# A change to a kernel

A Trainium2 kernel in raw Bass. Each change is traced through the code before it is run; then its result is given, and at the end why.

## The inputs

The reference program's inputs, by name, type and shape:

~~~text
x: float32 [100000, 64]
src: int32 [25000]
dst: int32 [25000]
edge_attr_3: float32 [25000, 3]
edge_weight: float32 [25000]
L0_gnn_w_proj: float32 [4, 64, 64]
L0_gnn_radial_score: float32 [4, 64]
L0_gnn_tangential_score: float32 [4, 64]
L0_gnn_radial_distance_scale: float32 []
L0_gnn_w_out: float32 [64, 64]
L1_gnn_nb_W: float32 [3, 64, 64]
L1_gnn_nb_b: float32 [3, 64]
L1_gnn_self_W: float32 [3, 64, 64]
L1_gnn_self_b: float32 [3, 64]
L1_gnn_att1_W: float32 [3, 128, 64]
L1_gnn_att1_b: float32 [3, 64]
L1_gnn_att2_W: float32 [3, 64, 1]
L1_gnn_att2_b: float32 [3, 1]
~~~

## The kernel

This version passes the check below. Parts that the changes do not touch are left out, as marked.

~~~python
from contextlib import ExitStack
import numpy as np
import concourse.bass as bass
from concourse import mybir
F32 = mybir.dt.float32
BF16 = mybir.dt.bfloat16
I32 = mybir.dt.int32
ALU = mybir.AluOpType
ACT = mybir.ActivationFunctionType
AX = mybir.AxisListType
ds = bass.ds
P = 128
N, F = 100000, 64
E = 25000
HEADS, LAYERS = 4, 3
H8 = 2 * HEADS
# ... lines 17 to 20 left out
T = 200
HT = T // 2
SLOTS = T * TE
C = 4
# ... lines 25 to 31 stand in the diff
PAIRS_IN = 2 * 16 * T // RING
ROWS_IN = PAIRS_IN + 16 * T // RING
FIRST = 10
# ... lines 35 to 41 left out
T1 = 196
# ... lines 43 to 46 left out
LOW = -1.0e38
HUGE = 3.4028234663852886e38
HC = 8
KC = T // HC
SCAN = KC * TE
RW = 8
# ... lines 53 to 58 stand in the diff
    ctx = ExitStack()
    with ctx:
        def sb(name, shape, dt=F32):
            return ctx.enter_context(nc.sbuf_tensor(name, shape, dt))
# ... lines 63 to 66 left out
        def at(ap, offset, pattern):
            return bass.AP(tensor=ap.tensor, offset=offset, ap=pattern)
        key_d = dram("keys", (2, SORT))
        e_d = dram("edge_rows", (E, ROWF))
# ... lines 71 to 73 left out
        flag_d = dram("tile_flags", (2, 2, T))
        pos_d = dram("position_of", (N, 1))
        x1_d = dram("x_after_layer0", (N, F))
        xt_d = [dram(f"layer_rows{l}", (SL1, F)) for l in range(2)]
        base_d = dram("base_rows", (NC1, P, C * F))
        row_d = dram("row_of_far_degree", (1, SL1), BF16)
# ... lines 80 to 95 stand in the diff
        EI = b1[:, 2048:2560].bitcast(I32)
        T1t, T2t = b1[:, 2560:3072], b1[:, 3072:3584]
        SG = b1[:, 4352:4368]
        PI = b1[:, 4368:4369].bitcast(I32)
        PB = b1[:, 4369:4376].bitcast(I32)
# ... lines 101 to 120 left out
        SMB = b2[0:RB1, 4100:4228].bitcast(BF16)
        PIX = [b2[0:RB1, 4300 + k * RB1:4300 + (k + 1) * RB1] for k in range(2)]
        PADT = b1[0:1, 9700:9828]
        INIT = b1[0:100, 10000:11000]
        node = [sb("node0", [P, T])]
# ... lines 126 to 133 stand in the diff
        XC = sb("XC", [P, 2, C, 2, F])
        SQ = sb("SQ", [P, 2, C, 2, F])
        VS = sb("VS", [P, 2, C, F])
        TS = sb("TS", [P, 2, C, F])
        stat = sb("stat", [P, 2, 3, 2 * C])
# ... lines 139 to 149 stand in the diff
        BT = den[:, 3200:4000].rearrange("p (t h) -> p t h", h=HEADS)
        NB = [den[:, k * 512:(k + 1) * 512].rearrange("p (t e) -> p t e", e=P) for k in range(2)]
        STg = [den[:, 2048 + k * 512:2560 + k * 512].rearrange("p (t e) -> p t e", e=P) for k in range(2)]
        IDS = den[0:64, 0:SCAN + 2]
        SQn = den[0:64, 0:SCAN]
# ... lines 155 to 159 left out
        crow = den[0:1, 4000:4400]
        carr = den[0:1, 4400:4800]
        FLS = den[0:F, 4000:4400].rearrange("f (t k) -> f t k", k=2)
# ... lines 163 to 169 stand in the diff
        bBuf = [tuple(regs[:, 6400 + (3 * k + i) * 512:6400 + (3 * k + i + 1) * 512].rearrange("p (r f) -> p r f", f=F) for i in range(3))
                for k in range(2)]
        TAB = regs[:, 9500:9884].bitcast(BF16).rearrange("p (k j) -> p k j", k=3)
# ... lines 173 to 190 left out
        X2 = den[0:1, 4240:4242]
        SUM = [G[:, b, 0:2].rearrange("p c d f -> p (c d) f") for b in range(2)]
        link, linkR, full, A1, A2r = [sb(n_, [1, RB1]) for n_ in ("link", "linkR", "full", "both_full", "both_fullR")]
        CR2 = sb("CR2", [1, 2])
# ... lines 195 to 202 stand in the diff
        perm_i = [perm0, VAL1[:, :].bitcast(I32)]
        posv = VAL0[:, :]
# ... lines 205 to 214 stand in the diff
        bias3 = sb("bias3", [P, LAYERS])
        rscale = sb("rscale", [P, 1])
        wT = b1[0:F, 11100:11100 + 512]
        ident = sb("ident", [P, P])
        eps_c = sb("eps_c", [P, 1])
        bank = [ctx.enter_context(nc.psum_tensor(f"bank{i}", [P, 512], F32)) for i in range(8)]
        s = {}
        def signal(name):
            if name not in s:
                s[name] = sem(name)
            return s[name]
        def pipelined(eng, stages, n=NCH):
# ... lines 227 to 240 left out
        def staged(n, stages):
            for i in range(n + max(lag for lag, _ in stages)):
                for lag, fn in stages:
                    if 0 <= i - lag < n:
                        fn(i - lag)
# ... lines 246 to 255 left out
        def tiles(c, shift=0):
            return slice(c * C + shift, c * C + shift + C) if isinstance(c, int) else ds(c * C + shift, C)
        def one(c, k):
            return slice(c * C + k, c * C + k + 1) if isinstance(c, int) else ds(c * C + k, 1)
        def bc(ap, n):
            return ap.unsqueeze(len(ap.shape)).broadcast_to([*ap.shape, n])
        ctx.enter_context(nc.allow_non_contiguous_dma(reason="columns of flags, biases and ends of tiles"))
        block = ctx.enter_context(nc.Block())
        def dense_rows(ap, c):
            if isinstance(c, int):
                return ap[0:P * RW * DCH, :].rearrange("(p c r) f -> c p r f", c=DCH, r=RW)[c]
            return ap[0:P * RW * DCH, :].rearrange("(p c r) f -> c p r f", c=DCH, r=RW)[ds(c, 1)].rearrange("o p r f -> (o p) r f")
# ... lines 268 to 291 stand in the diff
                                   dstat[0:n, k, 2].unsqueeze(2).broadcast_to([n, RW, F]), ALU.max, ALU.mult)
# ... lines 293 to 361 stand in the diff
                    b = c % 2
                    if c >= 2:
                        sp.wait_ge(signal(f"dl_out{b}"), 16 * (c // 2))
# ... lines 365 to 375 stand in the diff
            flat = lambda t_: t_[:, b].rearrange("p c d f -> p (c d) f")
            v.tensor_reduce(stat[:, b, 0], rows, AX.X, ALU.add)
            v.drain()
            v.scalar_tensor_tensor(flat(XC), bc(stat[:, b, 0], F), -1.0 / F, rows, ALU.mult, ALU.add).then_inc(signal(f"{tag}_cen"), 1)
            if c:
# ... lines 381 to 387 stand in the diff
            v.scalar_tensor_tensor(flat(XC), flat(XC), 0.0, bc(stat[:, b, 2], F), ALU.max, ALU.mult)
            v.drain()
        def norm_act(s_, tag, c, b, dtag, buf):
            if c:
                dense_root(s_, dtag, c - 1, 1 - b, P, buf)
            s_.wait_ge(signal(f"{tag}_cen"), c + 1)
            s_.activation(SQ[:, b], XC[:, b], ACT.Square).then_inc(signal(f"{tag}_sq"), 1)
            s_.wait_ge(signal(f"{tag}_var"), c + 1)
            s_.activation(stat[:, b, 2], stat[:, b, 1], ACT.Sqrt, bias=eps_c[:, :], scale=1.0 / F).then_inc(signal(f"{tag}_std"), 1)
            dense_square(s_, dtag, c, b, P, buf)
        def pair_need(c):
            return (32 * C) * (c // RING + 1)
        def first_in(k, n_=FIRST):
            return PAIRS_IN + (16 * C) * len(range(k, n_, RING))
        def rows_need(q):
            return first_in(q % RING) + (16 * GRP) * (q // RING + 1)
        def pairs(ap):
            return ap.rearrange("p c f -> p (c f)")
        def build_S_sp(sp, tag, o):
            def step(c, b, j):
# ... lines 408 to 410 left out
                src = node_d[o:o + 1, off:off + 512] if isinstance(c, int) else node_d[o:o + 1, ds(off, 512)]
                sp.dma_start(NB[b].rearrange("p t e -> p (t e)"), src.broadcast_to([P, 512])).then_inc(signal(f"{tag}_ids{b}"), 16)
            pipelined(sp, [(0, step)])
        def build_S_dve(v, tag, o):
            def step(c, b, j):
                v.wait_ge(signal(f"{tag}_ids{b}"), (j + 1) * 16)
                v.tensor_tensor(S[:, tiles(c), :], NB[b], bc(node[o][:, tiles(c)], P), ALU.is_equal).then_inc(signal(f"{tag}_made{b}"), 1)
            pipelined(v, [(0, step)])
            v.drain()
# ... lines 420 to 426 stand in the diff
            v.tensor_tensor(AB[:, 0:m], nl[:, 0:m], fu[:, 1:T], ALU.mult)
            v.tensor_tensor(BF_[:, 0:m], nl[:, 0:m], FLS[:, 0:m, 1], ALU.mult)
            v.tensor_tensor(BB[:, 0:m], nl[:, 0:m], FLS[:, 1:T, 0], ALU.mult)
# ... lines 430 to 441 left out
        def carry_sp(sp, tag, big, i=0):
            sp.wait_ge(signal(f"{tag}_carry"), 2 * i + 2)
            for q in range(4):
                sp.dma_start(big[CARRY + q // 2:CARRY + q // 2 + 1, (q % 2) * HT:(q % 2 + 1) * HT, :], CT[:, q, :]).then_inc(signal(f"{tag}_carried"), 16)
        def L0_sp(sp):
            for h in range(H8):
                rows = slice(h * HC, (h + 1) * HC)
                sp.dma_start(IDS[rows, 1:SCAN + 1].rearrange("c (k e) -> c k e", k=KC),
                             at(node_d, 128, [[KC * 128, HC], [128, KC], [1, TE]])).then_inc(signal("scan_ids"), 16)
                sp.dma_start(IDS[rows, 0:1], at(node_d, TE - 1, [[KC * 128, HC], [1, 1]])).then_inc(signal("scan_ids"), 16)
                sp.dma_start(IDS[rows, SCAN + 1:SCAN + 2], at(node_d, 128 + KC * 128, [[KC * 128, HC], [1, 1]])).then_inc(signal("scan_ids"), 16)
            for n_ in range(2):
                sp.wait_ge(signal("ends_up"), n_ + 1)
# ... lines 455 to 461 stand in the diff
        def L0_pool(g, top):
            def step(c, b, j):
                g.wait_ge(signal("n_rows"), c + 1)
                g.sem_inc(signal("turn"), 1)
# ... lines 466 to 469 left out
            for b in range(2):
                g.wait_ge(signal(f"n_out{b}"), 16 * C * (NCH // 2))
# ... lines 472 to 478 left out
        def row_carry(v, n_, is_max):
# ... lines 480 to 485 left out
            first = LOW if is_max else 0.0
# ... lines 487 to 504 left out
            v.tensor_tensor_scan(O[:, 1:64, 0], A_[:, 0:m], B_[:, 0:m], first, op0, op1)
            v.tensor_tensor_scan(O[:, 0:m, 1][:, ::-1], A2_[:, 0:m][:, ::-1], B2_[:, 0:m][:, ::-1], first, op0, op1)
            v.drain().then_inc(signal("carry_row"), 1)
# ... lines 508 to 530 stand in the diff
            v.drain()
            v.tensor_scalar(NEG, SAME, -1.0, -LOW, ALU.add, ALU.mult)
# ... lines 533 to 542 left out
            v.tensor_tensor(SL, SL, SQn, ALU.subtract).then_inc(signal("sm_sub"), 1)
# ... lines 544 to 570 left out
            def weigh(c, b, j):
                if not early(c):
                    v.wait_ge(signal("m_tp"), c - 1)
                v.tensor_tensor(Zs[b], big1[:, tiles(c), :].unsqueeze(2).broadcast_to([P, C, HEADS, F]),
                                bc(BT[:, tiles(c), :], F), ALU.mult).then_inc(signal("m_z"), 1)
            pipelined(v, [(0, weigh)])
            v.wait_ge(signal("flags"), 16)
# ... lines 578 to 586 left out
            def renew(c, b, j):
# ... lines 588 to 590 left out
                v.tensor_tensor(G[:, b, :, 0, :], bank[4 + b][:, 0:C * F].rearrange("p (c f) -> p c f", f=F), big2[:, tiles(c), :], ALU.add)
                v.tensor_copy(idx_s[:, b, :], scat_i[0][:, tiles(c)])
                v.drain().then_inc(signal("n_rows"), 1)
            pipelined(v, [(0, guard), (2, renew)])
# ... lines 595 to 616 stand in the diff
                s_.wait_ge(signal("sm_t"), q + 1)
                s_.activation(SLk[:, 4 * q:4 * q + n_, :], bank[q % 2][0:64, 0:n_ * P].rearrange("q (k e) -> q k e", e=P)[:, :, 0:TE], ACT.Copy).then_inc(signal("sm_in"), 1)
            s_.wait_ge(signal("sm_sub"), 1)
            s_.activation(SL, SL, ACT.Exp).then_inc(signal("sm_exp"), 1)
            def out_t(c, b, j):
                s_.wait_ge(signal("m_tp"), c + 1)
                s_.activation(ZTs[b][:, 0:512], bank[2 * b][:, :], ACT.Copy)
                s_.activation(ZTs[b][:, 512:1024], bank[2 * b + 1][:, :], ACT.Copy).then_inc(signal("m_ev"), 1)
            def out_v(c, b, j):
                s_.wait_ge(signal("m_mm"), c + 1)
                s_.activation(pairs(VS[:, b]), bank[4 + b][:, 0:C * F], ACT.Copy, scale=1.0 / HEADS).then_inc(signal("m_v"), 1)
                s_.activation(big1[:, tiles(c), :], bank[4 + b][:, 0:C * F].rearrange("p (c f) -> p c f", f=F), ACT.Copy, scale=1.0 / HEADS)
            pipelined(s_, [(0, out_t), (1, out_v), (2, lambda c, b, j: ends_act(s_, "m", c, b, j))])
            def widen(c, b, j):
                if not early(c):
                    s_.wait_ge(signal("n_sum"), c - 1)
                    s_.sem_inc(signal("turn"), 1)
                s_.activation(STg[b], S[:, tiles(c), :], ACT.Copy).then_inc(signal("n_st"), 1)
            def out_g(c, b, j):
                s_.wait_ge(signal("n_tp"), c + 1)
                s_.activation(pairs(TS[:, b]), bank[2 + b][:, 0:C * F], ACT.Copy).then_inc(signal("n_gt"), 1)
            s_.wait_ge(signal("m_carry_t"), 1)
            pipelined(s_, [(0, widen), (1, out_g)])
        def ends_act(s_, tag, c, b, j, base=0):
            s_.wait_ge(signal(f"{tag}_fl"), c + (base + 1))
            s_.sem_inc(signal("turn"), 1)
            s_.activation(FLS[:, tiles(c), :], bank[6 + b][0:F, 0:2 * C].rearrange("f (c k) -> f c k", k=2), ACT.Copy).then_inc(signal(f"{tag}_fl_c"), 1)
        def ends_pe(pe, tag, ready, c, b, j, base=0, base2=0):
# ... lines 645 to 647 left out
            pe.sem_inc(signal("turn"), 1)
            for k in range(C):
# ... lines 650 to 675 stand in the diff
                    pe.wait_ge(signal("sm_in"), q - 1)
                ins = pe.transpose(bank[q % 2][0:64, (k % 4) * P:(k % 4 + 1) * P], LGP[:, k * 64:(k + 1) * 64], ident[:, :])
                if k % 4 == 3 or k == KC - 1:
# ... lines 679 to 730 left out
        def ahead(g, use, order, issue):
            for i, c in enumerate(order):
                landed = signal(f"ring{i % RING}")
# ... lines 734 to 781 left out
        def L1_sp(sp):
            sp.wait_ge(signal("x1_fixed"), 1)
            sp.wait_ge(signal("flags1"), 32)
            for h in range(2):
                sp.dma_start(sameB[h * F:(h + 1) * F, 0:SL1 // 2], at(same_d, h * (SL1 // 2), [[0, F], [1, SL1 // 2]])).then_inc(signal("same_in"), 16)
            sp.dma_start(crossB[:, :], at(cross_d, 0, [[0, P], [1, 1]])).then_inc(signal("same_in"), 16)
            sp.wait_ge(signal("weights1_clear"), 1)
            for r in range(2):
                half = slice(r * F, (r + 1) * F)
                for k in range(2):
# ... lines 792 to 798 stand in the diff
                if c < DB:
                    b = c % 2
                    if c >= 2:
                        sp.wait_ge(signal(f"dl_out{b}"), 16 * (c // 2 + LOOP_B[2]))
                    sp.dma_start(bBuf[b][0], dense_rows(x1_d, c + DA)).then_inc(signal(f"dl_in{b}"), 16)
                if c:
                    e, b = c - 1, (c - 1) % 2
                    if e < NC1:
                        sp.wait_ge(signal("h_base"), e + 1)
                        sp.dma_start(base_d[e], VS[:, b].rearrange("p k f -> p (k f)")).then_inc(signal(f"h_stored{b}"), 16)
                    sp.wait_ge(signal("dl_done"), e + LOOP_B[1] + 1)
                    sp.dma_start(dense_rows(out, e + DA), bBuf[b][0]).then_inc(signal(f"dl_out{b}"), 16)
# ... lines 811 to 813 left out
            for l in range(LAYERS):
                def spread(c, l=l):
# ... lines 816 to 818 left out
                    sp.dma_start(RB[b], row_d[:, C * P * c:C * P * (c + 1)].broadcast_to([P, C * P])).then_inc(signal(f"o_ids{b}"), 16)
                def store(c, l=l):
                    sp.wait_ge(signal("q_out"), l * NC1 + c + 1)
                    sp.dma_start(sums_of(xt_d[l], c), TS[:, c % 2]).then_inc(signal(f"q_stored{c % 2}"), 16)
                def load(c):
                    b = c % 3
                    if c >= 3:
                        sp.wait_ge(signal("q2_fin"), c - 2)
                    sp.dma_start(LR[b][0].rearrange("p k f -> p (k f)"), base_d[c]).then_inc(signal(f"q2_ld{b}"), 16)
                    for n_ in range(2):
                        sp.dma_start(LR[b][1 + n_], sums_of(xt_d[n_], c)).then_inc(signal(f"q2_ld{b}"), 16)
# ... lines 830 to 834 left out
                else:
                    for b in range(2):
                        sp.wait_ge(signal(f"h_stored{b}"), 16 * len(range(b, NC1, 2)))
                    staged(NC1, [(0, spread), (2, load)])
        def L1_dve(v):
            v.wait_ge(signal("x1_fixed"), 1)
            v.memset(wb, 0.0)
# ... lines 842 to 850 stand in the diff
            v.tensor_scalar(QI[1], QI[0], 8, None, ALU.logical_shift_right)
# ... lines 852 to 866 left out
            for c in range(NC1):
# ... lines 868 to 875 left out
                v.tensor_tensor(VS[:, b].rearrange("p k f -> p (k f)"), flat8(G, b)[:, 0:256], flat8(XC, b)[:, 0:256], ALU.add).then_inc(signal("h_base"), 1)
                v.drain().then_inc(signal("h_xc"), 1)
# ... lines 878 to 884 stand in the diff
                v.wait_ge(signal(f"dl_out{b}"), 16 * DB)
# ... lines 886 to 951 left out
        def aggregate_dve(v, l):
# ... lines 953 to 957 left out
            def select(c):
# ... lines 959 to 969 left out
                v.tensor_tensor(by_pair(Z[b]), by_pair(far[:, C * c:C * c + C, :]), bc(VAL1[:, C * c:C * c + C].rearrange("p (h q) -> p q h", h=2), F), ALU.mult).then_inc(signal("z_done"), 1)
# ... lines 971 to 981 left out
            def final(c):
# ... lines 983 to 989 left out
                v.drain()
# ... lines 991 to 997 stand in the diff
                    c, b = order[i], i % 2
                    if l == 0:
                        norm_act(s_, "h", c, b, LOOP_B, bBuf)
                        s_.wait_ge(signal("h_xc"), c + 1)
                        s_.activation(far[:, C * c:C * c + C, :].rearrange("p k f -> p (k f)"), flat8(XC, b)[:, 256:512], ACT.Copy).then_inc(signal("h_cc"), 1)
# ... lines 1003 to 1005 left out
                    s_.activation(FT[b], bank[b][:, 256:512], ACT.Copy).then_inc(signal("h_e1"), 1)
                def e2(i, l=l):
# ... lines 1008 to 1010 left out
                    s_.activation(F12[b][:, 256:512], bank[2 + b][:, 256:512], ACT.Relu, bias=bias1[:, 1, l:l + 1]).then_inc(signal("h_e2"), 1)
                def e3(i, l=l):
# ... lines 1013 to 1016 left out
                    s_.activation(HH[b], bank[4 + b][:, 0:256], ACT.Relu, bias=bias2[:, l:l + 1]).then_inc(signal("h_e3"), 1)
# ... lines 1018 to 1027 left out
                def rows(c, l=l):
# ... lines 1029 to 1035 left out
        def L1_pe(pe):
# ... lines 1037 to 1041 left out
            for l in range(LAYERS):
                order = order_of(l)
                def turn(i, l=l, order=order):
                    c, b = order[i], i % 2
                    if l or i >= 2:
                        pe.wait_ge(signal("h_e1"), l * NC1 + i - 1)
                    if l == 0:
                        pe.wait_ge(signal("h_xc"), c + 1)
                        for q in range(4):
                            ins = pe.transpose(bank[b][:, q * P:(q + 1) * P], flat8(XC, b)[:, q * P:(q + 1) * P], ident[:, :])
                    else:
                        pe.wait_ge(signal(f"ring{i % RING}"), ring_need(USE_POS + l, i))
                        for q in range(2):
                            ins = pe.transpose(bank[b][:, (2 + q) * P:(3 + q) * P], far[:, C * c + 2 * q:C * c + 2 * q + 2, :].rearrange("p h f -> p (h f)"), ident[:, :])
                    ins.then_inc(signal("h_t"), 1)
# ... lines 1057 to 1123 left out
        def _(sp):
# ... lines 1125 to 1135 left out
            for r in range(2):
# ... lines 1137 to 1143 left out
                sp.dma_start(rsT[:, r * HEADS:(r + 1) * HEADS], a[("L0_gnn_radial_score", "L0_gnn_tangential_score")[r]].rearrange("h f -> f h"), allow_slow_non_contiguous=True).then_inc(wi, 16)
            sp.dma_start(bias3[:, :], at(a["L1_gnn_att2_b"], 0, [[0, P], [1, LAYERS]])).then_inc(wi, 16)
            sp.dma_start(rscale[:, :], at(a["L0_gnn_radial_distance_scale"], 0, [[0, P], [1, 1]])).then_inc(wi, 16)
# ... lines 1147 to 1154 left out
            sp.dma_start(TR[:, 0:254].rearrange("r (h j) -> r h j", h=2).bitcast(F32),
                         at(key_d, 0, [[TE, HT], [HT * TE, 2], [1, 127]])).then_inc(signal("keys_back"), 16)
            sp.dma_start(TR[:, 254:512].bitcast(F32), at(key_d, SORT - 1, [[256, HT], [1, 258]])).then_inc(signal("keys_back"), 16)
            sp.wait_ge(signal("decoded"), 1)
            sp.dma_start(at(node_d, 128, [[128, HT], [HT * 128, 2], [1, 128]]), NTt[:, 0:2, :]).then_inc(signal("nodes_out"), 16)
            for k, t_ in enumerate((NLt, FUt)):
                sp.dma_start(at(flag_d, k * T, [[1, HT], [HT, 2]]), t_[:, 0:2], allow_slow_non_contiguous=True).then_inc(signal("nodes_out"), 16)
            for off in (0, 128 + T * 128):
# ... lines 1163 to 1176 stand in the diff
            v.memset(tiny_c[:, :], 1e-6)
            v.memset(A2[:, :], 0.0)
# ... lines 1179 to 1181 left out
            v.memset(Et, 0.0).then_inc(signal("pads_set"), 1)
# ... lines 1183 to 1219 left out
            turns = 0
# ... lines 1221 to 1312 left out
            flags = [bank[5][0:1, 200 + k * RB1:200 + (k + 1) * RB1] for k in range(3)]
# ... lines 1314 to 1322 left out
            v.tensor_tensor(A1[:, 0:RB1 - 1], link[:, 1:RB1], full[:, 0:RB1 - 1], ALU.mult)
            v.memset(A2r[:, :], 0.0)
# ... lines 1325 to 1336 stand in the diff
        def _(s_):
# ... lines 1338 to 1344 stand in the diff
        def _(pe):
            pe.wait_ge(signal("iotas"), 1)
            pe.wait_ge(signal("weights_in"), 16 * 16)
            for h in range(HEADS):
                ins = pe.transpose(bank[6][0:F, h * P:(h + 1) * P], wp4[:, h, :], ident[:, :])
            ins.then_inc(signal("scores_t"), 1)
            pe.wait_ge(signal("scores_c"), 1)
# ... lines 1352 to 1354 left out
            for turn in range(1, 8):
                src = (KA, KB)[end_side[7 + turn - 1]]
                pe.wait_ge(signal("turn_in"), 2 * turn - 1)
# ... lines 1358 to 1360 left out
                src = (KA, KB)[mid_side[turn - 1]]
                pe.wait_ge(signal("turn_in"), 2 * turn)
# ... lines 1363 to 1385 left out
        def _(g):
# ... lines 1387 to 1406 left out
            for c in range(NCH):
                landed = signal(f"ring{c % RING}")
# ... lines 1409 to 1415 stand in the diff
                                             bass.IndirectOffsetOnAxis(ap=by_e[d][:, c * C + k:c * C + k + 1], axis=0),
                                             bounds_check=top, oob_is_err=False).then_inc(landed, 16)
            g.wait_ge(signal("indices_ready"), 1)
            g.wait_ge(signal("tables_out"), 16 * 3)
            def fetch_dst(c0, c1):
                for c in range(c0, c1):
                    landed = signal(f"ring{c % RING}")
                    if c - c0 >= RING:
                        g.wait_ge(landed, first_in(c % RING, c - RING + 1) if c0 == 0 else ring_need(USE_DST, c - RING))
                    for u in range(C * c, C * c + C):
                        g.indirect_dma_start(farf[:, u:u + 1], None, dstf_d, bass.IndirectOffsetOnAxis(ap=perm_i[1][:, u:u + 1], axis=0),
                                             bounds_check=top, oob_is_err=False).then_inc(landed, 16)
            for k in range(RING):
                g.wait_ge(signal(f"ring{k}"), PAIRS_IN)
            fetch_dst(0, FIRST)
            for k in range(RING):
# ... lines 1432 to 1439 stand in the diff
                    g.wait_ge(landed, rows_need(q - RING))
                for t in range(q * GRP, (q + 1) * GRP):
                    g.indirect_dma_start(big[:, t, :], None, e_d, bass.IndirectOffsetOnAxis(ap=perm0[:, t:t + 1], axis=0),
                                         bounds_check=top, oob_is_err=False).then_inc(landed, 16)
            for k in range(RING):
                g.wait_ge(signal(f"ring{k}"), first_in(k) + 16 * T // RING)
# ... lines 1446 to 1473 left out
~~~

## The check

Each version is built for the chip and then run in the instruction-level simulator with its race detector on. The run must end, and the outputs must be finite and agree with the reference within bounds. A version can fail by a data race, a semaphore race, a deadlock, NaN or inf, wrong values, a read of memory that it has not written, or a refusal by the build. The simulator fills memory that was never written with NaN and refuses most reads of bytes that still belong to an earlier tile. The race detector takes semaphore waits and drains, with what follows from them, as order. Queue order serves between TensorE's matmuls and transposes, except in the row-tile case below; on another engine it does not order a compute instruction's write after an earlier compute instruction's read, whatever the distance. It also counts as data races, when nothing orders them, two engines on one PSUM bank and 32-partition quadrant, reads included; two matmuls from different row tiles of one tiling mode into one bank and quadrant; and two Pool instructions in which different Q7 cores both read or both write the same 16 partitions, the cores being counted from each operand's start partition. A wait on an engine's compute instruction covers its earlier compute instructions. Most reads of SBUF or PSUM bytes last written under another tensor's name are refused, padding included.

## Change 1, to the kernel above

~~~diff
--- before.py
+++ after.py
@@ -25,7 +25,8 @@
 NCH = T // C
 RING = 5
 DEEP = 24
-ROWF = 2 * F + 1
+ROWF = 2 * F + H8
+ROWB = 3
 GRP = 5
 NG = T // GRP
 EP_ = 125
@@ -53,6 +54,8 @@
 DCH = 96
 DB = NCH
 DA = DCH - DB
+RUN = DA + 2
+DEPTH = 5
 TAILP = (N - P * RW * DCH) // (2 * RW)
 assert P * RW * DCH + 2 * RW * TAILP == N
 def build(nc, a, out):
@@ -80,16 +83,15 @@
         same_d = dram("same_as_before", (1, SL1), BF16)
         cross_d = dram("one_run_across", (1, 1))
         big = sb("big", [P, T, ROWF])
-        big1, big2 = big[:, :, 0:F], big[:, :, F + 1:ROWF]
+        big1, big2, LG = big[:, :, 0:F], big[:, :, F + H8:ROWF], big[:, :, F:F + H8]
         regs = sb("regs", [P, T * F])
         den = sb("den", [P, 9 * RW * F + 192])
         S = regs[:, :].bitcast(BF16).rearrange("p (t e) -> p t e", e=P)
         flat_big = big[:, :, :].rearrange("p t f -> p (t f)")
         b1, b2 = flat_big[:, 0:T * F], flat_big[:, T * F:2 * T * F]
-        dX = [den[:, (3 * k) * 512:(3 * k + 1) * 512].rearrange("p (r f) -> p r f", f=F) for k in range(3)]
-        dC = [den[:, (3 * k + 1) * 512:(3 * k + 2) * 512].rearrange("p (r f) -> p r f", f=F) for k in range(3)]
-        dQ = [den[:, (3 * k + 2) * 512:(3 * k + 3) * 512].rearrange("p (r f) -> p r f", f=F) for k in range(3)]
-        dstat = sb("dstat", [P, 3, 3, RW])
+        dX, dC, dQ = [[den[:, k * 512:(k + 1) * 512].rearrange("p (r f) -> p r f", f=F) for k in ks]
+                      for ks in (range(DEPTH), range(DEPTH, DEPTH + 2), range(DEPTH + 2, DEPTH + 4))]
+        dstat = sb("dstat", [P, 2, 3, RW])
         KA, KB = b1[:, 0:512], b1[:, 512:1024]
         NI = b1[:, 1024:1536].bitcast(I32)
         NF = b1[:, 1536:2048]
@@ -126,8 +128,8 @@
         scat_i = [sb(f"scat_i{o}", [P, n_], I32) for o, n_ in enumerate((T, T1))]
         own_i = sb("own_i", [P, T1], I32)
         far_i = sb("far_i", [P, T1], I32)
-        pos_i = sb("pos_i", [P, T1], I32)
-        perm0 = sb("perm0", [P, T], I32)
+        late = sb("late", [P, 3 * T1])
+        pos_i = late[:, 0:T1].bitcast(I32)
         posn = b2[:, 1416:1416 + T1].bitcast(I32)
         stepn = b2[:, 1700:1956].bitcast(I32)
         G = sb("G", [P, 2, C, 2, F])
@@ -139,11 +141,12 @@
         idx_s = sb("idx_s", [P, 2, C], I32)
         Gf = G[:, :, :, :, :].rearrange("p b c d f -> p (b c d f)")
         by_e = [Gf[:, k * T:(k + 1) * T].bitcast(I32) for k in range(2)]
-        w_e = Gf[:, 2 * T:3 * T]
+        wz = Gf[:, 2 * T:4 * T].rearrange("p (t r) -> p t r", r=2)
+        perm0 = Gf[:, 4 * T:5 * T].bitcast(I32)
+        w_e = b2[:, 8300:8300 + T]
         GR = regs[:, 0:DEEP * 8 * F].rearrange("p (r c d f) -> p r c d f", c=C, d=2, f=F)
-        ROW = b2[:, 6000:6000 + 2 * C * ROWF].rearrange("p (b c f) -> p b c f", b=2, f=ROWF)
-        DT = [regs[0:F + 1, k * GRP * P:(k + 1) * GRP * P] for k in range(2)]
-        SE = sb("SE", [P, T, 2])
+        ROW = b2[:, 6000:6000 + ROWB * C * ROWF].rearrange("p (b c f) -> p b c f", b=ROWB, f=ROWF)
+        SE = late[:, 0:2 * T].rearrange("p (t k) -> p t k", k=2)
         Zs = [t_[:, :, :, :, :].rearrange("p b c d f -> p (b c d f)").rearrange("p (c h f) -> p c h f", c=C, f=F) for t_ in (G, XC)]
         ZTs = [SQ[:, :, :, :, :].rearrange("p b c d f -> p (b c d f)"), den[:, 1024:2048]]
         LGP = regs[:, 9480:9480 + T * H8]
@@ -163,7 +166,7 @@
         AF, AB, BF_, BB = [den[0:F, k * 200:(k + 1) * 200] for k in range(4)]
         CF = den[0:F, 1024:1424].rearrange("f (k t) -> f k t", k=2)
         CT = den[0:HT, 1424:1680].rearrange("r (q f) -> r q f", f=F)
-        FLB = [sb(f"FLB{o}", [F, 2, T]) for o in range(1)]
+        FLB = TS[:, :, :, :].rearrange("p b c f -> p (b c f)")[0:F, 0:2 * T].rearrange("f (k t) -> f k t", k=2)
         far = b1.rearrange("p (u f) -> p u f", f=F)[:, 0:T1, :]
         ownT = b2[:, 0:SL1 // 2]
         sameB = regs[:, 0:SL1 // 4 + 1].bitcast(BF16)
@@ -195,8 +198,7 @@
         crossB = sb("crossB", [P, 1])
         VAL0 = sb("VAL0", [P, T1])
         VAL1 = sb("VAL1", [P, T1])
-        DCc = sb("DCc", [P, T1])
-        far_c = sb("far_c", [P, T1])
+        DCc, far_c = late[:, T1:2 * T1], late[:, 2 * T1:3 * T1]
         farf = sb("farf", [P, T1])
         steps = sb("steps", [P, 256])
         row_of = sb("row_of", [P, 1])
@@ -205,10 +207,10 @@
         smr = sb("smr", [RB1, 257])
         SWAP = sb("SWAP", [P, P])
         tiny_c = sb("tiny_c", [P, 1])
-        wp4 = sb("wp4", [P, HEADS, F])
+        wp4 = b2[:, 8600:8600 + HEADS * F].rearrange("p (h f) -> p h f", f=F)
         wm = sb("wm", [P, 2, F])
         rsT = sb("rsT", [F, H8])
-        A2 = sb("A2", [P, H8])
+        A2 = sb("A2", [P, 2 * H8])
         wo = sb("wo", [P, P])
         bias1 = sb("bias1", [P, 2, LAYERS])
         bias2 = sb("bias2", [P, LAYERS])
@@ -268,24 +270,27 @@
         def dense_tail(ap, u):
             return ap[P * RW * DCH:N, :].rearrange("(p u r) f -> u p r f", u=2, r=RW)[u]
         dBuf = list(zip(dX, dC, dQ))
-        assert all(len(range(k, DA + 2, 3)) == (DA + 2) // 3 for k in range(3))
-        RUN_A, RUN_B = ("da", 0, 0), ("da", DA + 2, (DA + 2) // 3)
-        LOOP_A, LOOP_B = ("dl", 0, 0), ("dl", DB, DB // 2)
-        def dense_stores(k):
-            return len(range(k, DA + 2, 3))
-        def dense_first(v, tag, c, k, n, j, buf):
+        RUN_A, RUN_B = ("da", 0, 0, DB), ("da", RUN, 1, DB + RUN)
+        LOOP_A, LOOP_B = ("dl", 0, 0, 0), ("dl", DB, DB // 2, DB + 2 * RUN)
+        def run_buf(c):
+            return {c % 2: (dX[c % DEPTH], dC[c % 2], dQ[c % 2])}
+        def run_parts(c):
+            return P if c < DA else TAILP
+        def run_need(tag, c):
+            return 16 * (tag[2] * len(range(c % DEPTH, RUN, DEPTH)) + c // DEPTH + 1)
+        def dense_first(v, tag, k, n, buf, landed, need):
             X_, C_, _ = buf[k]
-            v.wait_ge(signal(f"{tag[0]}_in{k}"), (j + (tag[2] + 1)) * 16)
+            v.wait_ge(landed, need)
             v.tensor_reduce(dstat[0:n, k, 0], X_[0:n], AX.X, ALU.add)
             v.drain()
             v.scalar_tensor_tensor(C_[0:n], dstat[0:n, k, 0].unsqueeze(2).broadcast_to([n, RW, F]), -1.0 / F,
-                                   X_[0:n], ALU.mult, ALU.add).then_inc(signal(f"{tag[0]}_cen"), 1)
+                                   X_[0:n], ALU.mult, ALU.add).then_inc(signal("dense_cen"), 1)
         def dense_second(v, tag, c, k, n, buf):
-            v.wait_ge(signal(f"{tag[0]}_sq"), c + (tag[1] + 1))
-            v.tensor_reduce(dstat[0:n, k, 1], buf[k][2][0:n], AX.X, ALU.add).then_inc(signal(f"{tag[0]}_var"), 1)
+            v.wait_ge(signal("dense_sq"), c + tag[3] + 1)
+            v.tensor_reduce(dstat[0:n, k, 1], buf[k][2][0:n], AX.X, ALU.add).then_inc(signal("dense_var"), 1)
         def dense_third(v, tag, c, k, n, buf):
             X_, C_, _ = buf[k]
-            v.wait_ge(signal(f"{tag[0]}_std"), c + (tag[1] + 1))
+            v.wait_ge(signal("dense_std"), c + tag[3] + 1)
             v.reciprocal(dstat[0:n, k, 2], dstat[0:n, k, 2])
             v.drain()
             v.scalar_tensor_tensor(C_[0:n], C_[0:n], 0.0,
@@ -293,69 +298,53 @@
             v.drain()
             v.tensor_tensor(X_[0:n], X_[0:n], C_[0:n], ALU.add).then_inc(signal(f"{tag[0]}_done"), 1)
         def dense_square(s_, tag, c, k, n, buf):
-            s_.wait_ge(signal(f"{tag[0]}_cen"), c + (tag[1] + 1))
-            s_.activation(buf[k][2][0:n], buf[k][1][0:n], ACT.Square).then_inc(signal(f"{tag[0]}_sq"), 1)
+            s_.wait_ge(signal("dense_cen"), c + tag[3] + 1)
+            s_.activation(buf[k][2][0:n], buf[k][1][0:n], ACT.Square).then_inc(signal("dense_sq"), 1)
         def dense_root(s_, tag, c, k, n, buf):
-            s_.wait_ge(signal(f"{tag[0]}_var"), c + (tag[1] + 1))
-            s_.activation(dstat[0:n, k, 2], dstat[0:n, k, 1], ACT.Sqrt, bias=eps_c[0:n, :], scale=1.0 / F).then_inc(signal(f"{tag[0]}_std"), 1)
-        def dense_sp(sp, tag, src, dst):
-            t_ = tag
-            def load(c, k, j):
-                if j is not None:
-                    sp.wait_ge(signal(f"{t_[0]}_out{k}"), (j + t_[2]) * 16)
-                if isinstance(c, int) and c >= DA:
-                    sp.dma_start(dX[k][0:TAILP], dense_tail(src, c - DA)).then_inc(signal(f"{t_[0]}_in{k}"), 16)
+            s_.wait_ge(signal("dense_var"), c + tag[3] + 1)
+            s_.activation(dstat[0:n, k, 2], dstat[0:n, k, 1], ACT.Sqrt, bias=eps_c[0:n, :], scale=1.0 / F).then_inc(signal("dense_std"), 1)
+        def run_sp(sp, tag, src, dst):
+            def load(c):
+                k = c % DEPTH
+                if c >= DEPTH:
+                    sp.wait_ge(signal(f"da_out{k}"), run_need(tag, c - DEPTH))
+                if c >= DA:
+                    sp.dma_start(dX[k][0:TAILP], dense_tail(src, c - DA)).then_inc(signal(f"da_in{k}"), 16)
                 else:
-                    sp.dma_start(dX[k], dense_rows(src, c)).then_inc(signal(f"{t_[0]}_in{k}"), 16)
-            def store(c, k):
-                sp.wait_ge(signal(f"{t_[0]}_done"), c + (t_[1] + 1))
-                if isinstance(c, int) and c >= DA:
-                    sp.dma_start(dense_tail(dst, c - DA), dX[k][0:TAILP]).then_inc(signal(f"{t_[0]}_out{k}"), 16)
+                    sp.dma_start(dX[k], dense_rows(src, c)).then_inc(signal(f"da_in{k}"), 16)
+            for c in range(DEPTH - 1):
+                load(c)
+            for c in range(RUN):
+                k = c % DEPTH
+                sp.wait_ge(signal("da_done"), c + tag[1] + 1)
+                if c >= DA:
+                    sp.dma_start(dense_tail(dst, c - DA), dX[k][0:TAILP]).then_inc(signal(f"da_out{k}"), 16)
                 else:
-                    sp.dma_start(dense_rows(dst, c), dX[k]).then_inc(signal(f"{t_[0]}_out{k}"), 16)
-            for c in range(3):
-                load(c, c, None)
-            turns = (DA - 3) // 3
-            with sp.Fori(0, turns) as j:
-                for k in range(3):
-                    store(j * 3 + k, k)
-                    load(j * 3 + k + 3, k, j + 1)
-            for c in range(3 * turns, DA + 2):
-                store(c, c % 3)
-                if c + 3 < DA + 2:
-                    load(c + 3, c % 3, c // 3 + 1)
-            for k in range(3):
-                sp.wait_ge(signal(f"{t_[0]}_out{k}"), 16 * (dense_stores(k) + t_[2]))
-        def dense_dve(v, tag):
-            t_, parts = tag, lambda c: P if not isinstance(c, int) or c < DA else TAILP
-            dense_first(v, t_, 0, 0, P, 0, dBuf)
-            dense_first(v, t_, 1, 1, P, 0, dBuf)
-            dense_second(v, t_, 0, 0, P, dBuf)
-            turns = (DA - 2) // 3
-            with v.Fori(0, turns) as j:
-                for k in range(3):
-                    c, slot = j * 3 + k + 2, (k + 2) % 3
-                    dense_third(v, t_, j * 3 + k, (slot + 1) % 3, P, dBuf)
-                    dense_first(v, t_, c, slot, P, j + (k + 2) // 3, dBuf)
-                    dense_second(v, t_, j * 3 + k + 1, (slot + 2) % 3, P, dBuf)
-            for c in range(3 * turns + 2, DA + 4):
-                dense_third(v, t_, c - 2, (c - 2) % 3, parts(c - 2), dBuf)
-                if c < DA + 2:
-                    dense_first(v, t_, c, c % 3, parts(c), c // 3, dBuf)
-                if c - 1 < DA + 2:
-                    dense_second(v, t_, c - 1, (c - 1) % 3, parts(c - 1), dBuf)
-        def dense_act(s_, tag):
-            t_, parts = tag, lambda c: P if not isinstance(c, int) or c < DA else TAILP
-            dense_square(s_, t_, 0, 0, P, dBuf)
-            turns = (DA - 1) // 3
-            with s_.Fori(0, turns) as j:
-                for k in range(3):
-                    dense_square(s_, t_, j * 3 + k + 1, (k + 1) % 3, P, dBuf)
-                    dense_root(s_, t_, j * 3 + k, k, P, dBuf)
-            for c in range(3 * turns, DA + 2):
-                if c + 1 < DA + 2:
-                    dense_square(s_, t_, c + 1, (c + 1) % 3, parts(c + 1), dBuf)
-                dense_root(s_, t_, c, c % 3, parts(c), dBuf)
+                    sp.dma_start(dense_rows(dst, c), dX[k]).then_inc(signal(f"da_out{k}"), 16)
+                if c + DEPTH - 1 < RUN:
+                    load(c + DEPTH - 1)
+            run_stored(sp, tag)
+        def run_stored(eng, tag):
+            for c in range(RUN - DEPTH, RUN):
+                eng.wait_ge(signal(f"da_out{c % DEPTH}"), run_need(tag, c))
+        def run_dve(v, tag):
+            def first(c):
+                dense_first(v, tag, c % 2, run_parts(c), run_buf(c), signal(f"da_in{c % DEPTH}"), run_need(tag, c))
+            first(0)
+            first(1)
+            dense_second(v, tag, 0, 0, P, run_buf(0))
+            for c in range(RUN):
+                dense_third(v, tag, c, c % 2, run_parts(c), run_buf(c))
+                if c + 2 < RUN:
+                    first(c + 2)
+                if c + 1 < RUN:
+                    dense_second(v, tag, c + 1, (c + 1) % 2, run_parts(c + 1), run_buf(c + 1))
+        def run_act(s_, tag):
+            dense_square(s_, tag, 0, 0, P, run_buf(0))
+            for c in range(RUN):
+                if c + 1 < RUN:
+                    dense_square(s_, tag, c + 1, (c + 1) % 2, run_parts(c + 1), run_buf(c + 1))
+                dense_root(s_, tag, c, c % 2, run_parts(c), run_buf(c))
         def pairs_sp(sp):
             for c in range(NCH + 1):
                 if c < NCH:
@@ -365,11 +354,12 @@
                     sp.dma_start(dBuf[b][0], dense_rows(a["x"], c + DA)).then_inc(signal(f"dl_in{b}"), 16)
                 if c:
                     e, b = c - 1, (c - 1) % 2
-                    sp.wait_ge(signal("g_row"), e + 1)
-                    sp.dma_start(at(e_d, e * C * ROWF, [[T * ROWF, EP_], [1, C * ROWF]]),
-                                 ROW[0:EP_, b].rearrange("p c f -> p (c f)")).then_inc(signal(f"e_out{b}"), 16)
                     sp.wait_ge(signal("dl_done"), e + 1)
                     sp.dma_start(dense_rows(x1_d, e + DA), dBuf[b][0]).then_inc(signal(f"dl_out{b}"), 16)
+                    sp.wait_ge(signal("g_row"), e + 1)
+                    sp.wait_ge(signal("g_copy"), e + 1)
+                    sp.dma_start(at(e_d, e * C * ROWF, [[T * ROWF, EP_], [1, C * ROWF]]),
+                                 ROW[0:EP_, e % ROWB].rearrange("p c f -> p (c f)")).then_inc(signal(f"e_out{e % ROWB}"), 16)
             for b in range(2):
                 sp.wait_ge(signal(f"dl_out{b}"), 16 * (NCH // 2))
         def norm_dve(v, tag, c, b, dtag, buf, rows):
@@ -381,7 +371,7 @@
                 dense_third(v, dtag, c - 1, 1 - b, P, buf)
             v.wait_ge(signal(f"{tag}_sq"), c + 1)
             v.tensor_reduce(stat[:, b, 1], flat(SQ), AX.X, ALU.add).then_inc(signal(f"{tag}_var"), 1)
-            dense_first(v, dtag, c, b, P, c // 2, buf)
+            dense_first(v, dtag, b, P, buf, signal(f"{dtag[0]}_in{b}"), 16 * (c // 2 + dtag[2] + 1))
             v.wait_ge(signal(f"{tag}_std"), c + 1)
             v.reciprocal(stat[:, b, 2], stat[:, b, 2])
             v.drain()
@@ -420,7 +410,7 @@
             v.tensor_copy(SE[:, :, :], S[:, :, TE:])
             v.drain().then_inc(signal(f"{tag}_S"), 1)
         def carry_dve(v, tag, i=0):
-            nl, fu = FLB[0][:, 0, :], FLB[0][:, 1, :]
+            nl, fu = FLB[:, 0, :], FLB[:, 1, :]
             m = T - 1
             v.wait_ge(signal(f"{tag}_fl_c"), NCH * (i + 1))
             v.tensor_tensor(AF, nl, fu, ALU.mult)
@@ -455,7 +445,7 @@
                 sp.dma_start(crow[0:1, 0:320], ccol[0:64, 0:5]).then_inc(signal("ends_row"), 16)
                 sp.wait_ge(signal("carry_row"), n_ + 1)
                 sp.dma_start(ccol[0:64, 5:7], carr[0:1, 0:128]).then_inc(signal("carry_col"), 16)
-            sp.dma_start(FLB[0][:, :, :], at(flag_d, 0, [[0, F], [1, 2 * T]])).then_inc(signal("flags"), 16)
+            sp.dma_start(FLB[:, :, :], at(flag_d, 0, [[0, F], [1, 2 * T]])).then_inc(signal("flags"), 16)
             sp.wait_ge(signal("alpha_out"), 4)
             build_S_sp(sp, "s0", 0)
             carry_sp(sp, "m", big1)
@@ -508,23 +498,39 @@
             v.wait_ge(signal("carry_col"), 16 * (n_ + 1))
         def L0_dve(v):
             v.wait_ge(signal("e_in"), 16 * 3)
+            v.tensor_scalar(wz[:, :, 0], w_e, rscale[:, 0:1], -1.0, ALU.mult, ALU.mult)
+            v.drain()
+            def scored(c):
+                v.wait_ge(signal("g_lg"), c + 1)
+                v.tensor_tensor(ROW[:, c % ROWB, :, F:F + H8].rearrange("p c (r h) -> p c r h", h=HEADS),
+                                bank[2 + c % 2][:, 0:C * H8].rearrange("p (c r h) -> p c r h", c=C, h=HEADS),
+                                bc(wz[:, tiles(c), :], HEADS), ALU.add).then_inc(signal("g_row"), 1)
             for c in range(NCH):
-                b = c % 2
+                b, r = c % 2, c % ROWB
                 v.wait_ge(signal(f"ring{c % RING}"), pair_need(c))
                 rows = GR[:, c % DEEP]
                 norm_dve(v, "g", c, b, LOOP_A, dBuf, rows.rearrange("p c d f -> p (c d) f"))
                 if c >= 2:
-                    v.wait_ge(signal(f"e_out{b}"), 16 * (c // 2))
-                v.tensor_tensor(ROW[:, b, :, 0:F], XC[:, b, :, 1, :], XC[:, b, :, 0, :], ALU.subtract)
-                v.tensor_copy(ROW[:, b, :, F], w_e[:, tiles(c)])
-                v.tensor_tensor(ROW[:, b, :, F + 1:], rows[:, :, 0, :], XC[:, b, :, 0, :], ALU.add).then_inc(signal("g_row"), 1)
+                    v.wait_ge(signal("g_copy"), c - 1)
+                    v.wait_ge(signal("g_tp"), c - 1)
+                v.tensor_tensor(VS[:, b], XC[:, b, :, 1, :], XC[:, b, :, 0, :], ALU.subtract).then_inc(signal("g_dl"), 1)
+                if c >= ROWB:
+                    v.wait_ge(signal(f"e_out{r}"), 16 * (c // ROWB))
+                v.tensor_tensor(ROW[:, r, :, F + H8:], rows[:, :, 0, :], XC[:, b, :, 0, :], ALU.add).then_inc(signal("g_own"), 1)
                 dense_second(v, LOOP_A, c, b, P, dBuf)
+                if c:
+                    scored(c - 1)
             dense_third(v, LOOP_A, NCH - 1, 1, P, dBuf)
-            dense_dve(v, RUN_A)
-            for k in range(3):
-                v.wait_ge(signal(f"da_out{k}"), 16 * dense_stores(k))
+            scored(NCH - 1)
+            run_dve(v, RUN_A)
+            run_stored(v, RUN_A)
             v.wait_ge(signal("nodes_out"), 16 * 5)
-            v.wait_ge(signal("lg_ready"), NG)
+            for k in range(RING):
+                v.wait_ge(signal(f"ring{k}"), first_in(k) + 16 * T // RING)
+            LGc, LPv = LG.rearrange("p (c k) h -> p h k c", c=HC), LGP.rearrange("p (k h c) -> p h k c", k=KC, h=H8)
+            for h in range(H8):
+                v.tensor_copy(LPv[:, h], LGc[:, h])
+            v.drain().then_inc(signal("sm_lg"), 1)
             v.wait_ge(signal("scan_ids"), 16 * 24)
             v.tensor_tensor(SAME, IDS[:, 1:SCAN + 2], IDS[:, 0:SCAN + 1], ALU.is_equal)
             v.tensor_tensor(ccol[0:64, 4:5], IDS[:, 1:2], IDS[:, SCAN:SCAN + 1], ALU.is_equal)
@@ -595,22 +601,17 @@
         def L0_act(s_):
             s_.wait_ge(signal("scores_c"), 2)
             for c in range(NCH):
-                norm_act(s_, "g", c, c % 2, LOOP_A, dBuf)
+                b = c % 2
+                norm_act(s_, "g", c, b, LOOP_A, dBuf)
+                s_.wait_ge(signal("g_tp"), c + 1)
+                if c >= 2:
+                    s_.wait_ge(signal("g_lg"), c - 1)
+                s_.activation(pairs(TS[:, b]), bank[b][:, 0:C * F], ACT.Copy).then_inc(signal("g_dt"), 1)
+                if c >= ROWB:
+                    s_.wait_ge(signal(f"e_out{c % ROWB}"), 16 * (c // ROWB))
+                s_.activation(ROW[:, c % ROWB, :, 0:F], VS[:, b], ACT.Copy).then_inc(signal("g_copy"), 1)
             dense_root(s_, LOOP_A, NCH - 1, 1, P, dBuf)
-            dense_act(s_, RUN_A)
-            def rows_t(q):
-                b = q % 2
-                s_.wait_ge(signal("d_tp"), q + 1)
-                if q >= 2:
-                    s_.wait_ge(signal("d_lg"), q - 1)
-                s_.activation(DT[b][:, 0:3 * P], bank[2 * b][0:F + 1, 0:3 * P], ACT.Copy)
-                s_.activation(DT[b][:, 3 * P:5 * P], bank[2 * b + 1][0:F + 1, 0:2 * P], ACT.Copy).then_inc(signal("d_ev"), 1)
-            def logits(q):
-                s_.wait_ge(signal("d_lg"), q + 1)
-                s_.activation(LGPk[:, q % GRP * GRP:(q % GRP + 1) * GRP, :, q // GRP],
-                              bank[4 + q % 2][:, 0:GRP * H8].rearrange("p (k h) -> p k h", h=H8), ACT.Copy).then_inc(signal("lg_ready"), 1)
-            LGPk = LGP.rearrange("p (k h c) -> p k h c", k=KC, h=H8)
-            staged(NG, [(0, rows_t), (1, logits)])
+            run_act(s_, RUN_A)
             SLk = SL.rearrange("q (k e) -> q k e", e=TE)
             for q in range(7):
                 n_ = min(4, KC - 4 * q)
@@ -650,26 +651,22 @@
                 ins = pe.matmul(bank[6 + b][0:F, 2 * k:2 * k + 2], VS[:, b, k, :], SE[:, one(c, k), :].rearrange("p o k -> p (o k)"), start=True, stop=True)
             ins.then_inc(signal(f"{tag}_fl"), 1)
         def L0_pe(pe):
-            def turn(q):
-                b = q % 2
-                pe.wait_ge(signal(f"ring{q % RING}"), rows_need(q))
-                if q >= 2:
-                    pe.wait_ge(signal("d_ev"), q - 1)
-                for k in range(GRP):
-                    ins = pe.transpose(bank[2 * b + k // 3][0:F + 1, (k % 3) * P:(k % 3 + 1) * P], big[:, q * GRP + k, 0:F + 1], ident[:, :])
-                ins.then_inc(signal("d_tp"), 1)
-            def score(q):
-                b = q % 2
-                pe.wait_ge(signal("d_ev"), q + 1)
-                if q >= 2:
-                    pe.wait_ge(signal("lg_ready"), q - 1)
-                for k in range(GRP):
-                    ins = pe.matmul(bank[4 + b][:, k * H8:(k + 1) * H8], DT[b][:, k * P:(k + 1) * P], A2[0:F + 1, :], start=True, stop=True)
-                ins.then_inc(signal("d_lg"), 1)
             pe.wait_ge(signal("scores_c"), 2)
-            pe.wait_ge(signal("scale_in"), 1)
-            staged(NG, [(0, turn), (1, score)])
-            pe.wait_ge(signal("lg_ready"), NG)
+            for c in range(NCH):
+                b = c % 2
+                pe.wait_ge(signal("g_dl"), c + 1)
+                if c >= 2:
+                    pe.wait_ge(signal("g_dt"), c - 1)
+                for q in range(C // 2):
+                    ins = pe.transpose(bank[b][:, q * P:(q + 1) * P], pairs(VS[:, b, 2 * q:2 * q + 2, :]), ident[:, :])
+                ins.then_inc(signal("g_tp"), 1)
+                pe.wait_ge(signal("g_dt"), c + 1)
+                if c >= 2:
+                    pe.wait_ge(signal("g_row"), c - 1)
+                for q in range(C // 2):
+                    ins = pe.matmul(bank[2 + b][:, q * 2 * H8:(q + 1) * 2 * H8], pairs(TS[:, b, 2 * q:2 * q + 2, :]), A2[:, :], start=True, stop=True)
+                ins.then_inc(signal("g_lg"), 1)
+            pe.wait_ge(signal("sm_lg"), 1)
             for k in range(KC):
                 q = k // 4
                 if q >= 2 and k % 4 == 0:
@@ -792,7 +789,7 @@
                     sp.dma_start(wb[half, k, :, half], a[("L1_gnn_nb_W", "L1_gnn_self_W")[k]].rearrange("l i o -> i l o")).then_inc(signal("weights1_in"), 16)
                     sp.dma_start(at1[half, k, :, half], a["L1_gnn_att1_W"][:, k * F:(k + 1) * F, :].rearrange("l i o -> i l o")).then_inc(signal("weights1_in"), 16)
                 sp.dma_start(at2[half, :, 48 + 49 * r:49 + 49 * r], a["L1_gnn_att2_W"].rearrange("l f o -> f l o"), allow_slow_non_contiguous=True).then_inc(signal("weights1_in"), 16)
-            dense_sp(sp, RUN_B, x1_d, out)
+            run_sp(sp, RUN_B, x1_d, out)
             sp.wait_ge(signal("pos_split"), 2)
             sp.dma_start(at(row_d, 0, [[P, RB1], [RB1 * P, 2], [1, P]]), ER).then_inc(signal("row_out"), 16)
             for c in range(DB + 1):
@@ -842,9 +839,8 @@
             v.memset(at1, 0.0)
             v.memset(at2, 0.0)
             v.drain().then_inc(signal("weights1_clear"), 1)
-            dense_dve(v, RUN_B)
-            for k in range(3):
-                v.wait_ge(signal(f"da_out{k}"), 32 * dense_stores(k))
+            run_dve(v, RUN_B)
+            run_stored(v, RUN_B)
             v.wait_ge(signal("pos_in"), 1)
             v.tensor_copy(QI[0], DCc[:, :])
             v.drain()
@@ -878,7 +874,7 @@
                 dense_second(v, LOOP_B, c, b, P, bBuf)
             c = DB - 1
             dense_third(v, LOOP_B, c - 1, 1 - c % 2, P, bBuf)
-            dense_first(v, LOOP_B, c, c % 2, P, c // 2, bBuf)
+            dense_first(v, LOOP_B, c % 2, P, bBuf, signal(f"dl_in{c % 2}"), 16 * (c // 2 + LOOP_B[2] + 1))
             dense_second(v, LOOP_B, c, c % 2, P, bBuf)
             dense_third(v, LOOP_B, c, c % 2, P, bBuf)
             for b in range(2):
@@ -991,7 +987,7 @@
                 v.tensor_tensor(by_pair(SUM[b]), by_pair(SUM[b]), by_half(LR[d][1]), ALU.add).then_inc(signal("q2_fin"), 1)
             staged(NC1, [(0, hot), (1, select), (3, scan)] + ([(4, final)] if l == 2 else []))
         def L1_act(s_):
-            dense_act(s_, RUN_B)
+            run_act(s_, RUN_B)
             for l in range(LAYERS):
                 order = order_of(l)
                 def fill(i, l=l, order=order):
@@ -1163,14 +1159,15 @@
                 sp.dma_start(at(node_d, off, [[NTROW, 1], [1, 128]]), PADT).then_inc(signal("nodes_out"), 16)
             order1_tiles_sp(sp)
             pairs_sp(sp)
-            dense_sp(sp, RUN_A, a["x"], x1_d)
+            run_sp(sp, RUN_A, a["x"], x1_d)
             L0_sp(sp)
             L1_sp(sp)
             sp.wait_ge(signal("nodes_out"), 16 * 5)
             sp.wait_ge(signal("tables_out"), 16 * 3)
         @block.vector
         def _(v):
-            v.memset(Gf[:, 0:3 * T], 0.0).then_inc(signal("pads_set"), 1)
+            v.memset(w_e, 0.0)
+            v.memset(Gf[:, 0:2 * T], 0.0).then_inc(signal("pads_set"), 1)
             v.memset(NI, N)
             v.memset(eps_c[:, :], LN_EPS)
             v.memset(PADT, -1.0)
@@ -1325,12 +1322,6 @@
             v.drain()
             v.tensor_tensor(A2r[:, 0:RB1 - 1], linkR[:, 0:RB1 - 1], full[:, 1:RB1], ALU.mult)
             v.drain().then_inc(signal("indices_ready"), 1)
-            v.wait_ge(signal("weights_in"), 16 * 16)
-            v.wait_ge(signal("scores_c"), 2)
-            v.memset(A2[F:F + 1, :], 0.0)
-            v.drain()
-            v.tensor_scalar(A2[F:F + 1, 0:HEADS], rscale[F:F + 1, :].broadcast_to([1, HEADS]), -1.0, None, ALU.mult)
-            v.drain().then_inc(signal("scale_in"), 1)
             L0_dve(v)
             L1_dve(v)
         @block.scalar
@@ -1338,7 +1329,8 @@
             s_.wait_ge(signal("scores_t"), 1)
             s_.activation(wT, bank[6][0:F, :], ACT.Copy).then_inc(signal("scores_c"), 1)
             s_.wait_ge(signal("scores_t"), 2)
-            s_.activation(A2[0:F, :], bank[7][0:F, 0:H8], ACT.Copy).then_inc(signal("scores_c"), 1)
+            s_.activation(A2[0:F, 0:H8], bank[7][0:F, 0:H8], ACT.Copy)
+            s_.activation(A2[F:P, H8:], bank[7][F:P, 0:H8], ACT.Copy).then_inc(signal("scores_c"), 1)
             L0_act(s_)
             L1_act(s_)
         @block.tensor
@@ -1409,7 +1401,7 @@
                 if c >= RING:
                     g.wait_ge(landed, pair_need(c - RING))
                 if c >= DEEP:
-                    g.wait_ge(signal("g_row"), c - DEEP + 1)
+                    g.wait_ge(signal("g_own"), c - DEEP + 1)
                 for k in range(C):
                     for d in range(2):
                         g.indirect_dma_start(GR[:, c % DEEP, k, d, :], None, a["x"],
@@ -1432,8 +1424,8 @@
                 g.wait_ge(signal(f"ring{k}"), first_in(k))
             g.wait_ge(signal("nodes_out"), 16 * 5)
             g.wait_ge(signal("flags1"), 32)
-            for b in range(2):
-                g.wait_ge(signal(f"e_out{b}"), 16 * (NCH // 2))
+            for b in range(ROWB):
+                g.wait_ge(signal(f"e_out{b}"), 16 * len(range(b, NCH, ROWB)))
             for q in range(NG):
                 landed = signal(f"ring{q % RING}")
                 if q >= RING:
~~~

### Trace

1. The diff, in its order.
- Constants: `ROWF` 129 to 136, `ROWB` 3, `RUN` = DA + 2 = 48, `DEPTH` 5.
- `big` widens, and `LG` = columns 64..71. `dX` becomes five slots of `den`, `dC` and `dQ` two each; `dstat` has two.
- `late` holds `pos_i`, `DCc`, `far_c` and `SE`. `perm0` and `wz` move into `Gf`; `w_e` and `wp4` move into `b2`; `FLB` moves into `TS`. `ROW` has three slots.
- Dense functions share `dense_cen`, `dense_sq`, `dense_var`, `dense_std`. `run_sp`, `run_dve`, `run_act` replace the `Fori` loops.
- `pairs_sp` stores after `g_row` and `g_copy`.
- `L0_dve` makes `wz`, `g_dl`, `g_own`, `g_row`; `L0_act` makes `g_dt`, `g_copy`; `L0_pe` makes `g_tp`, `g_lg` in banks 0 to 3.
- The logits are copied from `LG` to `LGP` under `sm_lg`.
- The initial memset covers `w_e` and `Gf[:, 0:2T]`. The `scale_in` block is gone and `A2` gains a second block. Pool waits use `g_own` and three `e_out` semaphores.

2. Space. `big` grows 200*7*4 = 5600 bytes and `A2` 32. Removed: `dstat` 96, `perm0` 800, `SE` 1600, `FLB` 1600, `wp4` 1024. `late` takes 2352, the same as the three tensors it replaces. Net growth is 512 bytes per partition; the total cannot be formed from the printed lines. View ends: `ROW` ends at b2 6000+3*4*136 = 7632, `w_e` at 8500, `wp4` at 8856, all below 12800. `Gf` has 1024 elements and `perm0` ends at 1000. `den` has 4800 and `dQ[1]` ends at 4608.

3. Dense counters. With DB = 50 and DA = 46, LOOP_A uses base 0, RUN_A 50, RUN_B 98, LOOP_B 146. The four stages increment once per chunk, so totals are 50, 98, 146 and onward. `run_need(RUN_A, 0)` = 16, `run_need(RUN_A, 5)` = 32. Slot 0 serves 0,5,...,45, which is ten loads, so `run_need(RUN_B, 0)` = 16*(10+1) = 176. These agree with the increments.

4. Is a `dX` slot reloaded too early? At c = 1, SP stores 1, then `load(5)` waits for store 0 on `da_out0` at 16. At c = 43, `load(47)` waits for store 42. `dC` and `dQ` alternate: `dense_third(c)` comes before `first(c + 2)` on the Vector queue, and the `v.drain()` in `dense_first` stands between its reads and the new write of `dC`. ACT has read that `dQ` and `dC` by `dense_std`. The `dQ` reuse is ordered by `dense_cen` following `dense_second` of the older chunk. Closed.

5. Does the pair pipeline deadlock? At c = 3, DVE waits `g_copy` 2 and `g_tp` 2, both for chunk 1. It then waits `e_out0` at 16, the store of chunk 0. SP issues that store in its iteration 1 after `g_row` 1, which `scored(0)` gives at DVE iteration 1. `scored(2)` needs `g_lg` 3, which needs `g_dt` 3, which needs `g_tp` 3 and `g_dl` 3, all earlier than DVE iteration 3's tail. ACT at chunk 3 waits the same `e_out0`. At c = 49, `scored(48)` runs in the loop and `scored(49)` after it. `e_out0` gets 17 stores and `e_out1` also 17, `e_out2` 16, which the `len(range(...))` waits match. No cycle.

6. Banks. PE writes bank[b] after `g_dt` c-1, so ACT has read chunk c-2. PE writes bank[2+b] after `g_row` c-1, so DVE has read chunk c-2. `scored` takes one PSUM input and one SBUF input, which the Trainium skill's PSUM page permits on VectorE. At K = 128, transpose and matmul use whole-array rows, so there are no different row tiles. The start=True matmul for q = 1 clears bits, not data, of bank[2+b], and nothing there accumulates. Closed.

7. `A2` second block. ACT reads `bank[7][F:P, 0:H8]`. The matmul that writes bank 7 is in a left-out part, so whether it covers 128 partitions is not shown. `wp4` has 128 partitions and is transposed whole, giving 128 columns per head in `wT`, which is compatible. Not counted as a fault.

8. `rscale`. The removed block waited `weights_in` 256 on DVE, and DVE now reads `rscale[:, 0:1]` without it. PE waits `weights_in` 256 before its sort turns, and DVE consumes those turns in left-out lines. An order through PE is therefore likely, though the printed lines do not close it. `w_e` itself is cleared before the instruction carrying `pads_set` and is loaded under `e_in`.

9. `wz`. It is `Gf[:, 2 * T:4 * T]` viewed as (t r), so r = 0 is elements 400, 402, ..., 798 and r = 1 is 401, 403, ..., 799. The write is `v.tensor_scalar(wz[:, :, 0], w_e, ...)`, the even elements only. The read is `bc(wz[:, tiles(c), :], HEADS)` in `scored`, both r. Who writes r = 1? The memset was `Gf[:, 0:3 * T]` and is now `Gf[:, 0:2 * T]`, ending at element 399. `by_e` covers 0..399 and `perm0` 800..999. `wz` is a new name, and no added line writes `wz[:, :, 1]`.

10. Could something else clear elements 401..799? `norm_dve` writes `XC`, `SQ`, `stat`; the gathers go to `GR` in `regs`. `Zs[0]` and `renew` write `G` only after the softmax. `SUM` is used in L1. A left-out line would have to zero this range of `G` before layer 0, and none printed does. The first `scored(0)` reads elements 401, 403, 405, 407 unwritten for the tangential heads. With NaN there, ROW columns F+4..F+7 become NaN in every tile.

11. Remaining places. `perm0` in `Gf` is read by the row gathers, and DVE waits all five rings before G is rewritten. `FLB` in `TS` is loaded by SP after `ends_up`, hence after ACT's last `g_dt`. For `late`, the writes of `pos_i`, `DCc` and `far_c` stand in left-out lines, so their order after the last `SE` read is open.

12. Weighing. The unwritten half of `wz` is met at chunk 0 of the first layer on every schedule. The `rscale` order and the `late` overlap are only possible faults. The forecast is a read of never-written memory at the first `scored`, which would otherwise show as NaN in the logits.

Verdict before the run: it reads memory that it has not written, or goes out of bounds (chance of passing: 7 in 100).

### Result

The version read memory that it had not written, or went out of bounds.

~~~text
RuntimeError: Attempt to read data for sbuf tensor G (id: 16) accessed memory that's partially uninitialized
~~~

## Trying a fix

Step 9 of the trace found this fault: tensor G in the message holds wz, whose odd elements 401 to 799 nobody writes before scored(0). The message gives no offset; its id 16 is only G's number. Widening the shortened memset to 4 * T supplies those zeros.

~~~diff
--- before.py
+++ after.py
@@ -1168,5 +1168,5 @@
         def _(v):
             v.memset(w_e, 0.0)
-            v.memset(Gf[:, 0:2 * T], 0.0).then_inc(signal("pads_set"), 1)
+            v.memset(Gf[:, 0:4 * T], 0.0).then_inc(signal("pads_set"), 1)
             v.memset(NI, N)
             v.memset(eps_c[:, :], LN_EPS)
~~~

The memset now covers elements 0 to 799, and perm0 starts at 800. Later drains order it before the tensor_scalar that overwrites the even elements, so the tangential half stays zero. No space or semaphore count changes. The risks left are left-out scratch use of G, the partitions of bank 7 behind A2 and the order of the late views. They are probably sound, but unseen. Chance of passing: 83 in 100.

The patched version passed the check.

The run confirms that zeros over elements 400 to 799 let the version pass; it does not test the range of the memset part by part, and the patched version was not run on a chip. The patch cures the fault, adds no wait and gives up no part of the change. `v.memset(wz[:, :, 1], 0.0)` before the first `v.drain()` in `L0_dve` is another place. That no unprinted line writes those elements was inferred.

## Why change 1 failed

The rule that decides is the check's refusal to read memory never written. Before the change nothing read a second column: `w_e` was copied whole into one column of `ROW`. Zero for the second group of scores came from row F of `A2`, set to zero before only `0:HEADS` was filled from `rscale`. So zero is the right addend, and the repair is more than a filler.

A chip would be harmed too (not run): by the code, whatever SBUF held there would be added to the second group of four scores of every edge, and nothing printed makes it zero.

The trace in hindsight. The forecast was right, and steps 9 and 10 decided it. The patched version passes with that range filled.

Step 10 has one false aside: "`norm_dve` writes `XC`, `SQ`, `stat`". Of these three, `norm_dve` writes `XC` and `stat` but only reads `SQ`; `norm_act` writes it with `ACT.Square`. The conclusion about G stands.

Step 4 has another: "ACT has read that `dQ` and `dC`". ACT reads `dC` and writes `dQ` in `dense_square`; DVE reads `dQ` in `dense_second`. The order that the step gives for the reuse of `dQ` stands.

Recounted and right: 512 bytes of growth, bases 50, 98 and 146, the need of 176, and 17, 17 and 16 stores.

Steps 7, 8 and 11 rested partly on left-out lines. The lines behind the doubts about bank 7, `rscale` and the `late` overlap stand unchanged in the patched version, so the check found no fault in them there; that settles nothing for a chip.

To carry over. When an operand moves into a view with a new inner dimension, or an initial memset is shortened, list the elements that the writes before each read cover and compare them with that read over all inner indices. Here even the old `3 * T` would have left the odd elements 601 to 799 unwritten.
